# A change to a kernel

A Trainium2 kernel in raw Bass. Each change is traced through the code before it is run; then its result is given, and at the end why.

## The inputs

From the reference program:

~~~python
kernel_name = 'mk_gnn_resnorm_d4_gnn_r32_fb7b30'
~~~

The reference program's inputs, by name, type and shape:

~~~text
x: float32 [3125, 128]
src: int32 [103125]
dst: int32 [103125]
edge_attr_6: float32 [103125, 6]
edge_weight: float32 [103125]
L0_gnn_W1: float32 [128, 128]
L0_gnn_b1: float32 [128]
L0_gnn_W2: float32 [128, 128]
L0_gnn_b2: float32 [128]
L0_gnn_Wres: float32 [128, 128]
L0_gnn_bres: float32 [128]
L1_gnn_W1a: float32 [128, 128]
L1_gnn_b1a: float32 [128]
L1_gnn_W1b: float32 [128, 128]
L1_gnn_b1b: float32 [128]
L1_gnn_W2a: float32 [128, 128]
L1_gnn_b2a: float32 [128]
L1_gnn_W2b: float32 [128, 128]
L1_gnn_b2b: float32 [128]
L2_gnn_W: float32 [128, 128]
L2_gnn_bias: float32 [128]
L2_gnn_W_phi: float32 [128, 128]
L3_gnn_W: float32 [128, 128]
L3_gnn_b: float32 [128]
L3_gnn_We: float32 [6, 128]
L3_gnn_be: float32 [128]
~~~

## The kernel

This version passes the check below. Parts that the changes do not touch are left out, as marked.

~~~python
from contextlib import ExitStack
import concourse.bass as bass
from concourse import mybir
F32 = mybir.dt.float32
F16 = mybir.dt.float16
BF16 = mybir.dt.bfloat16
I32 = mybir.dt.int32
ALU = mybir.AluOpType
ACT = mybir.ActivationFunctionType
AX = mybir.AxisListType.X
NODES = 3125
EDGES = 103125
D = 128
NP = 125
NC = NODES // NP
SLOTS = 64
PAIRS = (NC + 1) // 2
BT4 = 4
BLOCK = 256
NBLK = -(-(EDGES + SLOTS) // BLOCK)
EP = NBLK * BLOCK
FE = 8
LO = 2 * NC
STEP_AT = (0, 32, 64, 96, NP)
STEPS = len(STEP_AT) - 1
BT = 4
UT = 2 * BT
UNITS = -(-NP // UT)
LAST_T = NP - UT * (UNITS - 1)
UNITS_TO = (4, 8, 12, UNITS)
PAIR_COLS = 128
SLOTS3 = 3
LAST_BANK = 6
SUM_BANK = 7
GRP = 4
GROUPS = -(-NC // GRP)
GCOL = GRP * NP
CG = 5
KCH = 5
W_KS = ((0, 12), (12, NC))
ROUNDS = 8
EPS_LN = 1e-5
GAMMA = 0.1
EPS_STEP = 0.1
WEIGHT_MAX = 1000.0
X_MAX = 60.0
X_SCALE = 1024.0
L1_MAX = 1.0
TILES = EP // 128
ORDERED = -(-EDGES // 128)
ROUND_MAGIC = 1.5 * 2 ** 23
def chunks_of(g):
    return min(GRP, NC - GRP * g)
def layer_of(r):
    return [0, 1, 1, 2, 2, 2, 2, 3][r]
def build_program(nc, x, edge_pairs, edge_w, dst_blocks, edge_feats, w, out):
    ctx = ExitStack()
    with ctx:
        def sb(name, shape, dt=F32):
            return ctx.enter_context(nc.sbuf_tensor(name, shape, dt))
        def sem(name):
            return ctx.enter_context(nc.semaphore(name))
        count_mats = nc.dram_tensor("count_mats", (PAIRS, 128, NC * 2 * NP), F16).ap()
        weight_mats = nc.dram_tensor("weight_mats", (PAIRS, 128, NC * 2 * NP), F32).ap()
        table = nc.dram_tensor("edge_table", (EP, 3), F32).ap()
        ps = ctx.enter_context(nc.psum_tensor("ps", [128, 8, 512], F32))
        ident = sb("ident", [128, 128])
# ... lines 68 to 70 left out
        XT = sb("XT", [D, NODES])
        parts_even = sb("parts_even", [NP, 2, NC, D], F16)
        S8 = sb("S8", [NP, NC, FE])
        dinv = sb("dinv", [NP, NC])
        degr = sb("degr", [NP, NC])
        dval = sb("dval", [NP, NC + 1])
        eps_col = sb("eps_col", [128, 1])
        one_col = sb("one_col", [128, 1])
        inv_n = sb("inv_n", [NP, NC])
        self_hi = sb("self_hi", [NP, NC])
        self_lo = sb("self_lo", [NP, NC])
        Wn = {k: sb("sb_" + k, [D, D]) for k in ("L0_W1", "L0_W2", "L0_Wres", "L3_W")}
        WT = {k: sb("sbT_" + k, [D, D]) for k in ("L1_W1a", "L1_W1b", "L1_W2a", "L1_W2b", "L2_W", "L2_Wphi")}
        W8 = sb("W8", [FE, D])
        be_row = sb("be_row", [1, D])
        bcol = sb("bcol", [D, 3])
        brow = sb("brow", [NP, 5, D])
        stats = sb("stats", [NP, 2, GRP, 6])
        mv = sb("mv", [NP, 2, GRP, 2])
        std = sb("std", [NP, 2, GRP])
        rstd = sb("rstd", [NP, 2, GRP])
        ptrf = sb("ptrf", [NP, NC])
        blkf = sb("blkf", [NP, NC])
        blki = sb("blki", [NP, NC], I32)
        ptr3 = sb("ptr3", [NP, NC], I32)
        ptr8 = sb("ptr8", [NP, NC], I32)
        flags = sb("flags", [128, 5])
        mode = sb("mode", [1, 1], I32)
        ARENA = 155520
        arena = sb("arena", [128, ARENA // 4])
        def at(off, parts, shape, dt=F32):
            size = 4 if dt in (F32, I32) else 2
            n = 1
            for s in shape:
                n *= s
            assert off % 4 == 0 and off + n * size <= ARENA, (off, shape)
            v = arena[0:parts, off // 4:off // 4 + -(-n * size // 4)]
            if dt != F32:
                v = v.bitcast(dt)[:, 0:n]
            names = "abcde"[:len(shape)]
            if len(shape) > 1:
                v = v.rearrange(f"p ({' '.join(names)}) -> p {' '.join(names)}",
                                **{names[i]: shape[i] for i in range(1, len(shape))})
            return v
# ... lines 115 to 118 left out
        before = at(0, NBLK // BT4, [BT4, NC, NP], F16)
# ... lines 120 to 131 left out
        after = at(91232, 128, [ORDERED], I32)
        STG_C = NC * 2 * NP
# ... lines 134 to 136 left out
        STEP_MAX = max(z - a for a, z in zip(STEP_AT, STEP_AT[1:]))
# ... lines 138 to 144 left out
        w_c = at(129704, 128, [PAIRS, NP, 2, 2], F16)
        attrs = [at(147328 + 2048 * i, NP, [SLOTS, FE]) for i in range(3)]
        slot_no = at(153472, NP, [SLOTS])
        slot_used = at(153728, NP, [SLOTS])
        w_max = at(153984, NP, [NC // CG])
        l1_max = at(154004, 128, [6])
        RING = 4
        ring_c = [at(25000 * i, 128, [2, NC, 2 * NP], F16) for i in range(RING)]
        ring_w = [at(50000 * (i // 2) + (24000 if i % 2 else 0), 128, [2, W_KS[i % 2][1] - W_KS[i % 2][0], 2 * NP])
                  for i in range(RING)]
        T1 = [at(100000 + 2000 * i, D, [GCOL]) for i in range(2)]
        T2 = [at(104000 + 2000 * i, D, [GCOL]) for i in range(2)]
        Y = [at(108000 + 2048 * i, NP, [GRP, D]) for i in range(2)]
        Z = [at(112096 + 2048 * i, NP, [GRP, D]) for i in range(2)]
        parts_odd = at(116192, NP, [2, NC, D], F16)
        Cn = at(128992, NP, [GROUPS * GRP, D])
        inv_deg = at(128992, D, [GROUPS, GRP * D])
        S8T = [at(143328 + 2000 * i, FE, [GCOL]) for i in range(2)]
        g_hot = [at(12500 * i, 128, [NODES]) for i in range(2)]
        g_sum = at(25000, 128, [NODES])
        g_node = at(37500, 128, [NODES])
        g_pairs = at(50000, 128, [TILES, 2], I32)
        g_dst = at(56464, 128, [TILES])
        g_feats = at(59696, 128, [TILES, FE])
        g_rows = at(116192, NP, [NC, D])
        g_x = [at(85552 + 512 * i, 128, [D]) for i in range(2)]
        g_f8 = [at(86576 + 32 * i, 128, [FE]) for i in range(2)]
        g_idx = [at(86640 + 4 * i, 128, [1], I32) for i in range(2)]
        g_zero = at(86656, 128, [128])
        h_dram = nc.dram_tensor("h_rows", (NODES, D), F32).ap()
        def parts(r):
            return parts_odd if r % 2 else parts_even
        def rows32(r):
            if r % 2:
                return at(116192, NP, [NC, D])
            return parts_even[:, :, :, :].rearrange("p a c f -> p (a c f)").bitcast(F32).rearrange("p (c f) -> p c f", f=D)
        consts = sem("consts")
        x_in = sem("x_in")
        first_in = sem("first_in")
        w_in = sem("w_in")
        first_ps = sem("first_ps")
        blk_ok = sem("blk_ok")
        dblk_in = [sem(f"dblk_in{i}") for i in range(NC // CG)]
        ptr_ok = sem("ptr_ok")
        sd_in = [sem(f"sd_in{i}") for i in range(NC // CG)]
        attrs_in = [sem(f"attrs_in{i}") for i in range(3)]
        attrs_ok = sem("attrs_ok")
        node_no_ok = sem("node_no_ok")
        before_ok = sem("before_ok")
        table_in = sem("table_in")
        table_ok = sem("table_ok")
        table_out = sem("table_out")
        rec_ok = sem("rec_ok")
        col_ps = sem("col_ps")
        col_ok = sem("col_ok")
        wt_ps = sem("wt_ps")
        wt_ok = sem("wt_ok")
        deg_ok = sem("deg_ok")
        sq_ok = sem("sq_ok")
        xt_ps = sem("xt_ps")
# ... lines 205 to 208 left out
        dve_chain = sem("dve_chain")
# ... lines 210 to 237 left out
        s1_done = sem("s1_done")
        t2_ready = sem("t2_ready")
        s2_done = sem("s2_done")
# ... lines 241 to 254 left out
        SUMS_PAD = 5
        OUT_PAD = 4
        def by_mode(eng, fast, general):
            eng.wait_ge(mode_ok, 1)
            m = eng.value_load(mode[0:1, 0:1], min_val=0, max_val=384)
            with eng.If(m == 0):
                fast()
            with eng.Else():
                general()
        block = ctx.enter_context(nc.Block())
        @block.sync
        def _(sp):
# ... lines 267 to 278 left out
            for i, k in enumerate(("L0_b2", "L0_bres", "L1_b1b", "L1_b2b", "L2_bias")):
                sp.dma_start(brow[:, i, :], w[k].rearrange("(o d) -> o d", o=1).to_broadcast([NP, D])).then_inc(w_in, 16)
            sp.wait_ge(consts, 2)
            sp.dma_start(W8[0:1, :], w["L3_b"].rearrange("(o d) -> o d", o=1)).then_inc(w_in, 16)
            sp.dma_start(W8[2:FE, :], w["L3_We"]).then_inc(w_in, 16)
            sp.dma_start(be_row[:, :], w["L3_be"].rearrange("(o d) -> o d", o=1)).then_inc(w_in, 16)
            flat = dst_blocks.rearrange("a b -> (a b)")
            for i, t in enumerate((here, after)):
                sp.dma_start(t, flat[i:i + 128 * ORDERED].rearrange("(p t) -> p t", p=128)).then_inc(order_in, 16)
            sp.wait_ge(table_ok, 1)
            sp.dma_start(table.rearrange("(p t) c -> p t c", t=TILES), t_rows).then_inc(table_out, 16)
            def store_out(g):
                q = GROUPS * (ROUNDS - 1) + g
                sp.wait_ge(y_ready, g + 1)
                n = chunks_of(g)
                sp.dma_start(out.rearrange("(p c) f -> p c f", c=NC)[:, GRP * g:GRP * g + n, :],
                             Z[q % 2][:, 0:n, :]).then_inc(y_out[g % 2], 16)
            def stores():
                for g in range(GROUPS):
                    store_out(g)
                sp.wait_ge(y_out[0], 16 * ((GROUPS + 1) // 2))
                sp.wait_ge(y_out[1], 16 * (GROUPS // 2))
            def general():
                sp.dma_start(g_pairs, edge_pairs.rearrange("(p t) c -> p t c", t=TILES)).then_inc(g_in, 16)
                sp.dma_start(g_feats, edge_feats.rearrange("(p t) c -> p t c", t=TILES)).then_inc(g_in, 16)
                stores()
# ... lines 305 to 331 left out
        def _(pool):
# ... lines 333 to 342 left out
            nc.gpsimd.iota(self_lo[:, :], [[1, NC]], base=1, channel_multiplier=0,
                           allow_small_or_imprecise_dtypes=True)
            nc.gpsimd.memset(W8[:, :], 0.0).then_inc(consts, 1)
            pool.wait_ge(consts, 1)
            nc.gpsimd.affine_select(out=ident[:, :], in_=ident[:, :], compare_op=ALU.not_equal, fill=1.0,
# ... lines 348 to 365 left out
            def general():
                nc.gpsimd.iota(g_node, [[1, NC], [NC, NP]], base=0, channel_multiplier=0,
                               allow_small_or_imprecise_dtypes=True)
                nc.gpsimd.memset(g_zero, 0.0).then_inc(g_consts, 1)
                pool.wait_ge(g_in, 32)
                for r in range(ROUNDS):
                    if r:
                        pool.wait_ge(parts_ready, GROUPS * r)
                        pool.dma_start(h_dram.rearrange("(p c) f -> p c f", c=NC), g_rows).then_inc(g_stored, 16)
                        pool.wait_ge(g_stored, 16 * r)
                    with pool.Fori(0, TILES // 2) as i:
                        for j in range(2):
                            tile = TILES * r + 2 * i + j
                            pool.wait_ge(g_used, tile + TILES + 1)
                            nc.gpsimd.tensor_copy(g_idx[j], g_pairs[:, bass.ds(2 * i + j, 1), 0]).then_inc(g_idx_ok, 1)
                            pool.wait_ge(g_idx_ok, tile + 1)
                            pool.sem_inc(g_idx_seen, 1)
                            nc.gpsimd.indirect_dma_start(g_x[j], None, h_dram if r else x,
                                                         bass.IndirectOffsetOnAxis(g_idx[j], 0)).then_inc(g_x_in[j], 16)
            def fast():
                feats_v = edge_feats.rearrange("(a b) t -> a (b t)", b=SLOTS)
                for c in range(NC):
                    if c >= 3:
                        pool.wait_ge(attrs_ok, c - 2)
                    nc.gpsimd.indirect_dma_start(attrs[c % 3].rearrange("p s t -> p (s t)"), None, feats_v,
                                                 bass.IndirectOffsetOnAxis(ptr8[:, c:c + 1], 1)).then_inc(attrs_in[c % 3], 16)
            by_mode(pool, fast, general)
        @block.vector
        def _(dve):
            v = nc.vector
            chain = [0]
            def link(ins):
                ins.then_inc(dve_chain, 1)
                chain[0] += 1
                dve.wait_ge(dve_chain, chain[0])
# ... lines 401 to 418 left out
            dve.wait_ge(x_in, 16)
            link(v.tensor_reduce(flags[0:NP, 4:5], Xn[:, :, :].rearrange("p c f -> p (c f)"), AX, ALU.max,
                                 apply_absolute_value=True))
            link(v.tensor_scalar(flags[0:NP, 4:5], flags[0:NP, 4:5], X_MAX, None, ALU.is_gt))
            dve.wait_ge(round_ok, 1)
            v.scalar_tensor_tensor(parts_even[:, 1], Xn[:, :, :], X_SCALE, parts_even[:, 0], ALU.mult,
                                   ALU.subtract).then_inc(parts0_ok, 1)
            dve.wait_ge(wt_ps, len(WT))
            for i, k in enumerate(WT):
                src = ps[:, 4 + i // 4, (i % 4) * D:(i % 4) * D + D]
                if k == "L2_W":
                    link(v.tensor_tensor(WT[k][:, :], src, raw_w[:, i, :], ALU.subtract))
                    link(v.scalar_tensor_tensor(WT[k][:, :], ident[:, :], -GAMMA, WT[k][:, :], ALU.mult, ALU.add))
                else:
                    link(v.tensor_copy(WT[k][:, :], src))
            link(v.tensor_tensor(W8[0:1, :], W8[0:1, :], be_row[:, :], ALU.add))
            link(v.tensor_tensor(Wn["L0_Wres"][:, :], Wn["L0_Wres"][:, :], ident[:, :], ALU.add))
            link(v.tensor_tensor(brow[:, 0, :], brow[:, 0, :], brow[:, 1, :], ALU.add))
            v.memset(stats[:, :, :, :], 0.0).then_inc(wt_ok, 1)
            dve.wait_ge(wt_ok, 1)
            ins = v.memset(l1_max, 0.0)
            link(ins)
            for i, k in enumerate(("L1_W1a", "L1_W1b", "L1_W2a", "L1_W2b")):
                v.tensor_reduce(l1_max[:, i:i + 1], WT[k][:, :], AX, ALU.max, apply_absolute_value=True)
            v.tensor_reduce(l1_max[:, 4:5], bcol[:, 1:3], AX, ALU.max, apply_absolute_value=True)
            link(v.tensor_reduce(l1_max[0:1, 5:6], brow[0:1, 2, :], AX, ALU.max, apply_absolute_value=True))
            link(v.tensor_reduce(flags[:, 3:4], l1_max, AX, ALU.max))
            link(v.tensor_scalar(flags[:, 3:4], flags[:, 3:4], L1_MAX, None, ALU.is_gt))
            for i in range(NC // CG):
                cs = slice(CG * i, CG * i + CG)
                dve.wait_ge(dblk_in[i], 16 * CG)
                link(v.tensor_tensor(cmp2[:, cs], dblk[:, cs], d_c[:, cs].to_broadcast([NP, CG, BLOCK]), ALU.is_lt))
                link(v.tensor_reduce(ptrf[:, cs], cmp2[:, cs], AX, ALU.add))
                link(v.scalar_tensor_tensor(ptrf[:, cs], blkf[:, cs], float(BLOCK), ptrf[:, cs], ALU.mult, ALU.add))
                link(v.tensor_scalar(ptrf[:, cs], ptrf[:, cs], float(EP - SLOTS), None, ALU.min))
                v.tensor_scalar(ptr3[:, cs], ptrf[:, cs], 3.0, None, ALU.mult)
                v.tensor_scalar(ptr8[:, cs], ptrf[:, cs], float(FE), None, ALU.mult).then_inc(ptr_ok, 1)
            last = SLOTS - 1
            v.memset(code_base[0:64], -2.0)
# ... lines 458 to 484 left out
            link(v.tensor_scalar(flags[0:NP, 2:3], flags[0:NP, 2:3], WEIGHT_MAX, None, ALU.is_gt))
            v.tensor_reduce(flags[:, 0:1], flags[:, :], AX, ALU.max).then_inc(flag_ok, 1)
            v.tensor_reduce(S8[:, :, 0], cntR[:, 0:NC, :], AX, ALU.add)
            link(v.tensor_reduce(S8[:, :, 1], w_slots, AX, ALU.add))
            def degrees():
                link(v.tensor_scalar(inv_n[:, :], S8[:, :, 0], 1.0, None, ALU.max))
                link(v.reciprocal(inv_n[:, :], inv_n[:, :]))
                v.tensor_scalar(degr[:, :], S8[:, :, 1], 1.0, None, ALU.add).then_inc(deg_ok, 1)
            degrees()
            dve.wait_ge(flag_ps, 1)
            v.tensor_copy(mode[:, :], ps[0:1, 6, 0:1]).then_inc(mode_ok, 1)
            def produce(q, u):
                t0, n, b = STEP_AT[u], STEP_AT[u + 1] - STEP_AT[u], u % 2
                eq = hot_lo[b][:, 0:n, 0:LO].rearrange("p t (a j) -> p t a j", j=2)
                def code(cols, wide):
                    return cols.rearrange("p q t j -> p (q t) j").unsqueeze(2).to_broadcast([128, n, wide // 2, 2])
                def numbers(row, wide):
                    return row.rearrange("p (a j) -> p a j", j=2).unsqueeze(1).to_broadcast([128, n, wide // 2, 2])
                used = UNITS_TO[u - 2] - (UNITS if u < 2 else 0)
                dve.wait_ge(sums_ok, UNITS * q + used + SUMS_PAD)
                v.tensor_tensor(eq, numbers(iota_lo, LO), code(lo_c[:, bass.ds(q, 1), t0:t0 + n, :], LO),
                                ALU.is_equal).then_inc(eq_ok, 1)
                v.tensor_tensor(hot_hi[b][:, 0:n, :].rearrange("p t (a j) -> p t a j", j=2), numbers(iota_hi, 128),
                                code(hi_c[:, bass.ds(q, 1), t0:t0 + n, :], 128), ALU.is_equal)
                dve.wait_ge(eq_ok, STEPS * q + u + 1)
                for k in range(2):
                    to = hot_lo[b][:, 0:n, LO + LO * k:2 * LO + LO * k].rearrange("p t (a j) -> p t a j", j=2)
                    ins = v.tensor_tensor(to, eq, code(w_c[:, bass.ds(q, 1), t0:t0 + n, k, :], LO), ALU.mult)
                ins.then_inc(hots_ok, 1)
# ... lines 514 to 528 left out
            def split(r, g, n, src, general):
                if general:
                    if r and g == 0:
                        dve.wait_ge(g_stored, 16 * r)
                    v.tensor_copy(g_rows[:, GRP * g:GRP * g + n, :], src).then_inc(parts_ready, 1)
                    dve.wait_ge(parts_ready, GROUPS * r + g + 1)
                    return
                to = parts(r + 1)
                cs = slice(GRP * g, GRP * g + n)
                link(v.tensor_copy(to[:, 0, cs, :], src))
                v.tensor_tensor(to[:, 1, cs, :], src, to[:, 0, cs, :], ALU.subtract).then_inc(parts_ready, 1)
            def scaled(r, g, n, src, z, scale, general):
                if general:
                    link(v.tensor_tensor(z, src, scale, ALU.mult))
                    split(r, g, n, z, True)
                else:
                    v.tensor_tensor(rows32(r + 1)[:, GRP * g:GRP * g + n, :], src, scale, ALU.mult).then_inc(parts_ready, 1)
            def first_sum(q, general):
                r, g = divmod(q, GROUPS)
# ... lines 548 to 562 left out
                if q >= 2:
                    dve.wait_ge(s2_done, q - 1)
                if r in (1, 2):
                    dve.wait_ge(rep_ok, g + 1)
                    dve.wait_ge(xt_ready, GROUPS * (r - 1) + g + 1)
                if layer_of(r) == 0:
                    v.tensor_tensor(t1, xt, pa, ALU.add).then_inc(t1_ready, 1)
                elif layer_of(r) == 1:
                    inv = inv_deg[:, g, 0:n]
# ... lines 572 to 576 left out
                    link(v.tensor_tensor(t1, pa, inv, ALU.mult))
                    v.tensor_tensor(t1, t1, xt, ALU.add).then_inc(t1_ready, 1)
                elif layer_of(r) == 3 and not general:
                    dve.wait_ge(xt_ready, GROUPS * (r - 1) + g + 1)
# ... lines 581 to 583 left out
            def finish(q, general):
                r, g = divmod(q, GROUPS)
                i, n = q % 2, chunks_of(g)
                cs = slice(GRP * g, GRP * g + n)
                y, z, xn = Y[i][:, 0:n, :], Z[i][:, 0:n, :], Xn[:, cs, :]
                pb = ps[0:NP, 2 + i, :].rearrange("p (c f) -> p c f", f=D)[:, 0:n, :]
                pc = ps[0:NP, 4 + i, :].rearrange("p (c f) -> p c f", f=D)[:, 0:n, :]
                scale = dinv[:, cs].unsqueeze(2).to_broadcast([NP, n, D])
                def bias(k):
                    return brow[:, k:k + 1, :].to_broadcast([NP, n, D])
                dve.wait_ge(s2_done, q + 1)
                if r == 0:
                    v.tensor_tensor(y, pc, bias(0), ALU.add).then_inc(s2_read, 1)
                    dve.wait_ge(s2_read, q + 1)
                    layer_norm(xn, y, i, n).then_inc(v_ready, 1)
                    dve.wait_ge(v_ready, q + 1)
                    split(r, g, n, xn, general)
                elif r == 1:
                    if g >= 2:
                        dve.wait_ge(s3_done, q - 1)
                    v.tensor_tensor(y, pc, bias(2), ALU.add).then_inc(s2_read, 1)
                    dve.wait_ge(s2_read, q + 1)
                    v.tensor_scalar(y, y, 0.0, None, ALU.max).then_inc(v_ready, 1)
                    dve.wait_ge(v_ready, q + 1)
                    split(r, g, n, y, general)
                elif r == 2:
                    dve.wait_ge(s3_done, q - 1)
                    v.tensor_tensor(y, pc, bias(3), ALU.add).then_inc(s2_read, 1)
                    dve.wait_ge(s2_read, q + 1)
                    link(v.scalar_tensor_tensor(y, y, 0.0, xn, ALU.max, ALU.add))
                    layer_norm(xn, y, i, n).then_inc(v_ready, 1)
                    dve.wait_ge(v_ready, q + 1)
                    v.tensor_copy(Cn[:, cs, :], xn)
                    scaled(r, g, n, xn, z, scale, general)
                elif layer_of(r) == 2:
                    cn = Cn[:, cs, :]
                    link(v.tensor_tensor(y, pb, scale, ALU.mult))
                    v.tensor_tensor(y, y, pc, ALU.add).then_inc(s2_read, 1)
                    dve.wait_ge(s2_read, q + 1)
                    v.tensor_tensor(y, y, bias(4), ALU.add).then_inc(pre_tanh, 1)
                    dve.wait_ge(tanh_ok, q - 3 * GROUPS + 1)
                    if r < 6:
                        v.scalar_tensor_tensor(cn, z, EPS_STEP, cn, ALU.mult, ALU.add).then_inc(v_ready, 1)
                        dve.wait_ge(v_ready, q + 1)
                        scaled(r, g, n, cn, z, scale, general)
                    else:
                        link(v.scalar_tensor_tensor(cn, z, EPS_STEP, cn, ALU.mult, ALU.add))
                        link(v.tensor_tensor(y, cn, xn, ALU.add))
                        layer_norm(xn, y, i, n).then_inc(v_ready, 1)
                        dve.wait_ge(v_ready, q + 1)
                        split(r, g, n, xn, general)
                else:
                    v.scalar_tensor_tensor(y, pc, 0.0, xn, ALU.max, ALU.add).then_inc(s2_read, 1)
                    dve.wait_ge(s2_read, q + 1)
                    if g >= 2:
                        dve.wait_ge(y_out[g % 2], 16 * (g // 2))
                    layer_norm(z, y, i, n).then_inc(y_ready, 1)
            def attributes(c):
                buf = attrs[c % 3]
                link(v.tensor_scalar(slot_used, slot_no, S8[:, c, 0:1], None, ALU.is_lt))
                dve.wait_ge(attrs_in[c % 3], 16 * (c // 3 + 1))
                link(v.tensor_tensor(buf, buf, slot_used.unsqueeze(2).to_broadcast([NP, SLOTS, FE]), ALU.mult))
                v.tensor_reduce(S8[:, c, 2:FE], buf[:, :, 2:FE].rearrange("p s f -> p f s"), AX, ALU.add).then_inc(attrs_ok, 1)
            def fast():
                dve.wait_ge(iotas, 1)
                dve.wait_ge(col_ok, 16)
                with dve.Fori(0, PAIRS) as q:
                    for u in range(STEPS):
                        produce(q, u)
                dve.wait_ge(sq_ok, 1)
                link(v.reciprocal(dinv[:, :], degr[:, :]))
                dve.wait_ge(xt0_ok, GROUPS)
                for q in range(ROUNDS * GROUPS):
                    first_sum(q, False)
                    finish(q, False)
                    if layer_of(q // GROUPS) == 2 and q - 3 * GROUPS < NC:
                        attributes(q - 3 * GROUPS)
            def general():
                dve.wait_ge(g_in, 32)
                dve.wait_ge(col_ok, 16)
                dve.wait_ge(g_consts, 1)
                link(v.tensor_copy(g_dst, g_pairs[:, :, 1]))
                def one_hots(a, m):
                    with dve.Fori(0, TILES // 2) as i:
                        for j in range(2):
                            tile = bass.ds(2 * i + j, 1)
                            dve.wait_ge(g_used, TILES * a + 2 * i + j + 1)
                            if a == 0:
                                v.tensor_copy(g_f8[j], g_feats[:, tile, :].rearrange("p a f -> p (a f)"))
                            v.tensor_scalar(g_hot[j], g_node, g_dst[:, tile], g_feats[:, tile, m],
                                            ALU.is_equal, ALU.mult).then_inc(g_hot_ok, 1)
                def take(a, n_part):
                    dve.wait_ge(g_used, TILES * (a + 1) + 2)
                    for g in range(GROUPS):
                        n = chunks_of(g) * NP
                        ins = v.tensor_copy(g_sum[0:n_part, GCOL * g:GCOL * g + n], ps[0:n_part, g, 0:n])
                    ins.then_inc(g_taken, 1)
                    dve.wait_ge(g_taken, a + 1)
                one_hots(0, 0)
                take(0, FE)
                dve.wait_ge(g_s8_ps, 1)
                link(v.tensor_copy(S8[:, :, :], ps[0:NP, 7, 0:NC * FE].rearrange("p (c f) -> p c f", f=FE)))
                dve.wait_ge(sq_ok, 1)
                degrees()
                dve.wait_ge(sq_ok, 2)
                link(v.reciprocal(dinv[:, :], degr[:, :]))
                dve.wait_ge(xt0_ok, GROUPS)
                for r in range(ROUNDS):
                    one_hots(r + 1, 1 if layer_of(r) == 2 else 0)
                    take(r + 1, 128)
                    for q in range(GROUPS * r, GROUPS * r + GROUPS):
                        first_sum(q, True)
                        finish(q, True)
            def count_again(path):
                def run():
                    at_branch = chain[0], lns[0]
                    path()
                    chain[0], lns[0] = at_branch
                return run
            by_mode(dve, count_again(fast), count_again(general))
        @block.scalar
        def _(act):
            s = nc.scalar
            for g in range(GROUPS):
                n = chunks_of(g) * NP
                act.wait_ge(xt_ps, g + 1)
                s.activation(XT[:, GCOL * g:GCOL * g + n], ps[:, 6 + g % 2, 0:n], ACT.Copy).then_inc(xt0_ok, 1)
            act.wait_ge(x_in, 16)
            s.activation(parts_even[:, 0], Xn[:, :, :], ACT.Copy, scale=X_SCALE).then_inc(round_ok, 1)
            for b in range(16):
                g, k = divmod(b, 4)
                n = min(4, PAIRS - 4 * g)
                act.wait_ge(col_ps, b + 1)
                src = ps[:, b % 4, 0:n * NP].rearrange("p (q t) -> p q t", t=NP).unsqueeze(3).to_broadcast([128, n, NP, 2])
                if k == 1:
# ... lines 719 to 722 left out
                ins.then_inc(col_ok, 1)
            act.wait_ge(deg_ok, 1)
            s.activation(degr[:, :], degr[:, :], ACT.Sqrt).then_inc(sq_ok, 1)
            def relu_bias(q):
                r, g = divmod(q, GROUPS)
                n = chunks_of(g) * NP
                act.wait_ge(s1_done, q + 1)
                if q >= 2:
                    act.wait_ge(s2_done, q - 1)
                s.activation(T2[q % 2][:, 0:n], ps[:, 2 + q % 2, 0:n], ACT.Relu if r == 0 else ACT.Identity,
                             bias=bcol[:, r:r + 1]).then_inc(t2_ready, 1)
            def columns(q):
                r, g = divmod(q, GROUPS)
                n = chunks_of(g) * NP
                act.wait_ge(s3_done, q + 1)
                s.activation(XT[:, GCOL * g:GCOL * g + n], ps[:, 6 + q % 2, 0:n], ACT.Copy).then_inc(xt_ready, 1)
            def fast():
                def sums_of(u, weight):
                    if u == UNITS - 1:
                        src = ps[:, LAST_BANK, 0:LAST_T * 2 * LO].rearrange("p (t m j) -> p m t j", t=LAST_T, j=2)
                    else:
                        bank = 2 * (u % SLOTS3)
                        src = ps[:, bank:bank + 2, :].rearrange("p b (t m j) -> p m (b t) j", t=BT, j=2)
                    return src[:, NC * weight:NC * weight + NC]
                def leave(q, odd, u):
                    n = 2 * (LAST_T if u == UNITS - 1 else UT)
                    cols = slice(2 * UT * u, 2 * UT * u + n)
                    act.wait_ge(sums_ok, UNITS * q + u + 1 + SUMS_PAD)
                    s.activation(stg_c[odd][:, :, cols].rearrange("p k (t j) -> p k t j", j=2), sums_of(u, 0),
                                 ACT.Copy).then_inc(counts_out, 1)
                    s.activation(stg_w[odd][:, :, cols].rearrange("p k (t j) -> p k t j", j=2), sums_of(u, 1),
                                 ACT.Copy).then_inc(weights_out, 1)
                def sum_out(q):
                    act.wait_ge(agg0_done, q + 3)
                    s.activation(sum0[:, bass.ds(q * (2 * NP), 2 * NP)].rearrange("p (j t) -> p j t", j=2),
                                 ps[:, SUM_BANK, 0:2 * NP].rearrange("p (t j) -> p j t", j=2), ACT.Copy,
                                 scale=1.0 / X_SCALE).then_inc(sum0_out, 1)
                def pair(q, odd, first=False):
                    act.wait_ge(stg_free, q + 1)
                    act.wait_ge(agg0_done, q + 1)
                    for u in range(UNITS):
                        leave(q, odd, u)
                    if not first:
                        sum_out(q - 1)
                act.sem_inc(sum0_out, 1)
                pair(0, 0, first=True)
                with act.Fori(1, PAIRS, 2) as q:
                    pair(q, 1)
                    pair(q + 1, 0)
                sum_out(PAIRS - 1)
                after_build(False)
            def general():
                act.wait_ge(deg_ok, 2)
                s.activation(degr[:, :], degr[:, :], ACT.Sqrt).then_inc(sq_ok, 1)
                after_build(True)
            def after_build(general):
                def take_degrees(g):
                    n = chunks_of(g) * NP
                    act.wait_ge(rep_ps, g + 1)
                    s.activation(inv_deg[:, g, 0:n], ps[:, g % 2, 0:n], ACT.Copy).then_inc(rep_ok, 1)
                if general:
                    for g in range(GROUPS):
                        take_degrees(g)
                lns = [0]
                for q in range(ROUNDS * GROUPS):
                    r, g = divmod(q, GROUPS)
                    i, n = q % 2, chunks_of(g)
                    if r < 3:
                        relu_bias(q)
                    if r == 0 and not general:
                        take_degrees(g)
                    if r == 7:
                        act.wait_ge(s1_done, q + 1)
                        if g >= 2:
                            act.wait_ge(s2_done, q - 1)
                        s.activation(S8T[i][:, 0:n * NP], ps[0:FE, 2 + i, 0:n * NP], ACT.Copy).then_inc(t2_ready, 1)
                    if not general and 1 <= q and (q - 1) // GROUPS < 7:
                        columns(q - 1)
                    if layer_of(r) == 2:
                        act.wait_ge(pre_tanh, q - 3 * GROUPS + 1)
                        s.activation(Z[i][:, 0:n, :], Y[i][:, 0:n, :], ACT.Tanh).then_inc(tanh_ok, 1)
                    if r in (0, 2, 6, 7):
                        lns[0] += 1
                        act.wait_ge(var_ready, lns[0])
                        s.activation(std[:, i, 0:n], mv[:, i, 0:n, 1], ACT.Sqrt, bias=eps_col[0:NP, :]).then_inc(std_ready, 1)
                    if general and r < 6:
                        columns(q)
            by_mode(act, fast, general)
        @block.tensor
        def _(pe):
# ... lines 813 to 828 left out
            for i, k in enumerate(WT):
                t.transpose(ps[:, 4 + i // 4, (i % 4) * D:(i % 4) * D + D], raw_w[:, i, :], ident[:, :]).then_inc(wt_ps, 1)
            for b in range(16):
                g, k = divmod(b, 4)
                if k == 0:
                    pe.wait_ge(rec_ok, -(-min(8 * g + 8, NC) // CG))
                if b >= 4:
                    pe.wait_ge(col_ok, b - 3)
                else:
                    pe.wait_ge(ptr_ok, 1)
                for j in range(min(4, PAIRS - 4 * g)):
                    q = 4 * g + j
                    ins = t.transpose(ps[:, b % 4, j * NP:j * NP + NP],
                                      rec[k][:, 2 * q:2 * q + 2, :].rearrange("p c s -> p (c s)"), ident[0:NP, 0:NP])
                ins.then_inc(col_ps, 1)
            def product1(q, general=False):
                r, g = divmod(q, GROUPS)
                n = chunks_of(g)
                bank = 2 + q % 2
                if q >= 2:
                    if r <= 2 or q - 2 < 3 * GROUPS:
                        pe.wait_ge(t2_ready, q - 1)
                    elif q - 2 < 7 * GROUPS:
                        pe.wait_ge(s2_read, q - 1)
                    else:
                        pe.wait_ge(t2_ready, q - 1 - 4 * GROUPS)
                if r < 3:
                    if r or general:
                        pe.wait_ge(t1_ready, q + 1)
                    lhs = (Wn["L0_W1"], WT["L1_W1a"], WT["L1_W2a"])[r]
                    rhs = T1[q % 2][:, 0:n * NP] if r or general else sum0[:, GCOL * g:GCOL * g + n * NP]
                    t.matmul(ps[:, bank, 0:n * NP], lhs[:, :], rhs, start=True, stop=True).then_inc(s1_done, 1)
                elif layer_of(r) == 2:
                    pe.wait_ge(t1_ready, q + 1)
                    for c in range(n):
                        ins = t.matmul(ps[0:NP, bank, c * D:c * D + D], T1[q % 2][:, c * NP:c * NP + NP],
                                       WT["L2_Wphi"][:, :], start=True, stop=True)
                    ins.then_inc(s1_done, 1)
                else:
                    if not general:
                        pe.wait_ge(attrs_ok, NC)
                    for c in range(n):
                        ins = t.transpose(ps[0:FE, bank, c * NP:c * NP + NP], S8[:, GRP * g + c, :], ident[0:NP, 0:NP])
                    ins.then_inc(s1_done, 1)
            def product2(q):
                r, g = divmod(q, GROUPS)
                n = chunks_of(g)
                if q >= 2:
                    pe.wait_ge(s2_read, q - 1)
                if r < 3:
                    pe.wait_ge(t2_ready, q + 1)
                if r == 7:
                    pe.wait_ge(t1_ready, q + 1)
                    pe.wait_ge(t2_ready, q + 1 - 4 * GROUPS)
                if layer_of(r) == 2:
                    pe.wait_ge(xt_ready, GROUPS * (r - 1) + g + 1)
                for c in range(n):
                    o = ps[0:NP, 4 + q % 2, c * D:c * D + D]
                    cols = slice(c * NP, c * NP + NP)
                    xt = XT[:, GCOL * g + c * NP:GCOL * g + c * NP + NP]
                    if r == 0:
                        terms = [(T2[q % 2][:, cols], Wn["L0_W2"]), (xt, Wn["L0_Wres"])]
                    elif layer_of(r) == 1:
                        terms = [(T2[q % 2][:, cols], WT["L1_W1b" if r == 1 else "L1_W2b"])]
                    elif layer_of(r) == 2:
                        terms = [(xt, WT["L2_W"])]
                    else:
                        terms = [(T1[q % 2][:, cols], Wn["L3_W"]), (S8T[q % 2][:, cols], W8)]
                    for i, (a, b) in enumerate(terms):
                        ins = t.matmul(o, a, b[:, :], start=(i == 0), stop=(i == len(terms) - 1))
                ins.then_inc(s2_done, 1)
            def transposes(q):
                r, g = divmod(q, GROUPS)
                pe.wait_ge(v_ready, q + 1)
                if q >= 2:
                    pe.wait_ge(xt_ready, q - 1)
                for c in range(chunks_of(g)):
                    k = GRP * g + c
                    src = Y[q % 2][:, c, :] if r == 1 else Cn[:, k, :] if 3 <= r < 6 else Xn[:, k, :]
                    ins = t.transpose(ps[:, 6 + q % 2, c * NP:c * NP + NP], src, ident[0:NP, 0:NP])
                ins.then_inc(s3_done, 1)
            def need_parts(r, g, k_end):
                if g == 0:
                    if r == 0:
                        pe.wait_ge(parts0_ok, 1)
                    else:
                        pe.wait_ge(parts_ready, GROUPS * (r - 1) + -(-k_end // GRP))
            def aggregate(q):
                r, g = divmod(q, GROUPS)
# ... lines 918 to 936 left out
                def weight_steps(slot, m, ks):
                    for k in ks:
                        if n == GCOL:
                            rhs = slot[:, :, k - W_KS[m][0], :]
                        else:
                            rhs = slot[:, 0, k - W_KS[m][0], 0:2 * NP:2]
                        ins = t.matmul(o, xs[:, k, :], rhs, start=(k == 0), stop=(k == NC - 1))
                    return ins
                def earlier_1():
                    if q >= 1:
                        product1(q - 1)
                    if q >= 2 and (q - 2) // GROUPS < 7:
                        transposes(q - 2)
                def earlier_2():
                    if q >= 1:
                        product2(q - 1)
# ... lines 953 to 971 left out
                else:
# ... lines 973 to 985 left out
                    need_parts(r, g, NC)
                    count_steps(slot, 4 * KCH, False).then_inc(item_used, 1)
            pe.wait_ge(flag_ok, 1)
            pe.wait_ge(xt0_ok, GROUPS)
            t.matmul(ps[0:1, 6, 0:1], flags[:, 0:1], one_col[:, :], start=True, stop=True).then_inc(flag_ps, 1)
            def spread_degrees(g):
                if g >= 2:
                    pe.wait_ge(rep_ok, g - 1)
                for c in range(chunks_of(g)):
                    k = GRP * g + c
                    ins = t.matmul(ps[:, g % 2, c * NP:c * NP + NP], inv_n[:, k:k + 1].to_broadcast([NP, 128]),
                                   ident[0:NP, 0:NP], start=True, stop=True)
                ins.then_inc(rep_ps, 1)
            def fast():
                pe.wait_ge(wt_ok, 1)
                pe.wait_ge(parts0_ok, 1)
                pe.sem_inc(sums_ok, SUMS_PAD)
                pe.sem_inc(weights_out, OUT_PAD)
                pe.sem_inc(agg0_done, 2)
                def sum_counts(q, odd, ks):
                    o = ps[:, SUM_BANK, 0:2 * NP]
                    for k in ks:
                        if k == 0:
                            pe.wait_ge(sum0_out, q + 1)
                        for j in range(2):
                            ins = t.matmul(o, parts_even[:, j, k, :], stg_c[odd][0:NP, k, :],
                                           start=(k == 0 and j == 0), stop=(k == NC - 1 and j == 1),
                                           skip_group_check=True)
                        if k == NC - 1:
                            ins.then_inc(agg0_done, 1)
                def places(u):
                    if u == UNITS - 1:
                        return [(LAST_BANK, 2 * LO, LAST_T)]
                    return [(2 * (u % SLOTS3) + i, PAIR_COLS, BT) for i in range(2)]
                def pair(q, odd, first=False):
                    for u in range(UNITS):
# ... lines 1022 to 1026 left out
                        for i, (bank, wide, n) in enumerate(places(u)):
                            for e in range(n):
                                o = wide * e
                                T = UT * u + BT * i + e - STEP_AT[step]
# ... lines 1031 to 1062 left out
            def general():
                pe.wait_ge(wt_ok, 1)
                pe.wait_ge(col_ok, 16)
                pe.wait_ge(g_consts, 1)
                pe.sem_inc(g_used, 2)
                def sums(a, lhs, n_part, own_rows):
                    for g in range(GROUPS):
                        n = chunks_of(g) * NP
                        t.matmul(ps[0:n_part, g, 0:n], g_zero[:, 0:n_part], g_node[:, GCOL * g:GCOL * g + n],
                                 start=True, stop=False, skip_group_check=True)
                    if own_rows:
                        for c in range(NC):
                            o = (c % GRP) * NP
                            t.matmul(ps[:, c // GRP, o:o + NP], g_rows[:, c, :], ident[0:NP, 0:NP],
                                     start=False, stop=False, skip_group_check=True)
                    with pe.Fori(0, TILES // 2) as i:
                        for j in range(2):
                            pe.wait_ge(g_hot_ok, TILES * a + 2 * i + j + 1)
                            if a:
                                pe.wait_ge(g_x_in[j], 8 * TILES * (a - 1) + 16 * i + 16)
                            for g in range(GROUPS):
                                n = chunks_of(g) * NP
                                ins = t.matmul(ps[0:n_part, g, 0:n], lhs[j], g_hot[j][:, GCOL * g:GCOL * g + n],
                                               start=False, stop=False, skip_group_check=True)
                            ins.then_inc(g_used, 1)
                pe.wait_ge(parts0_ok, 1)
                sums(0, g_f8, FE, False)
                pe.wait_ge(g_taken, 1)
                for c in range(NC):
                    ins = t.transpose(ps[0:NP, 7, c * FE:c * FE + FE], g_sum[0:FE, c * NP:c * NP + NP], ident[0:FE, 0:FE])
                ins.then_inc(g_s8_ps, 1)
                pe.wait_ge(deg_ok, 2)
                for g in range(GROUPS):
                    spread_degrees(g)
                pe.wait_ge(rep_ok, GROUPS)
                for r in range(ROUNDS):
                    if r:
                        pe.wait_ge(s2_read, GROUPS * r)
                        pe.wait_ge(xt_ready, GROUPS * min(r, 6))
                        pe.wait_ge(parts_ready, GROUPS * r)
                    sums(r + 1, g_x, 128, layer_of(r) == 2)
                    pe.wait_ge(g_taken, r + 2)
                    for q in range(GROUPS * r, GROUPS * r + GROUPS):
                        product1(q, general=True)
                        product2(q)
                        if r < 6:
                            transposes(q)
            by_mode(pe, fast, general)
_WEIGHTS = {
# ... lines 1112 to 1118 left out
def kernel(**inputs):
# ... lines 1120 to 1138 left out
    aps = {k: nc.dram_tensor("in_" + k, a.shape, mybir.dt.from_np(a.dtype), kind="ExternalInput").ap()
           for k, a in arrays.items()}
    out = nc.dram_tensor("out", (NODES, D), F32, kind="ExternalOutput").ap()
# ... lines 1142 to 1146 left out
~~~

## The check

Each version is built for the chip and then run in the instruction-level simulator with its race detector on. The run must end, and the outputs must be finite and agree with the reference within bounds. A version can fail by a data race, a semaphore race, a deadlock, NaN or inf, wrong values, a read of memory that it has not written, or a refusal by the build. The simulator fills memory that was never written with NaN and refuses most reads of bytes that still belong to an earlier tile.

## Change 1, to the kernel above

~~~diff
--- before.py
+++ after.py
@@ -20,6 +20,7 @@
 NBLK = -(-(EDGES + SLOTS) // BLOCK)
 EP = NBLK * BLOCK
 FE = 8
+BATCH = 128 // FE
 LO = 2 * NC
 STEP_AT = (0, 32, 64, 96, NP)
 STEPS = len(STEP_AT) - 1
@@ -39,6 +40,7 @@
 KCH = 5
 W_KS = ((0, 12), (12, NC))
 ROUNDS = 8
+S8_REST = FE * (NC - BATCH)
 EPS_LN = 1e-5
 GAMMA = 0.1
 EPS_STEP = 0.1
@@ -83,6 +85,9 @@
         WT = {k: sb("sbT_" + k, [D, D]) for k in ("L1_W1a", "L1_W1b", "L1_W2a", "L1_W2b", "L2_W", "L2_Wphi")}
         W8 = sb("W8", [FE, D])
         be_row = sb("be_row", [1, D])
+        W8_rep = sb("W8_rep", [128, D])
+        eights = sb("eights", [FE, 128])
+        own_chunk = sb("own_chunk", [128, BATCH])
         bcol = sb("bcol", [D, 3])
         brow = sb("brow", [NP, 5, D])
         stats = sb("stats", [NP, 2, GRP, 6])
@@ -159,7 +164,8 @@
         parts_odd = at(116192, NP, [2, NC, D], F16)
         Cn = at(128992, NP, [GROUPS * GRP, D])
         inv_deg = at(128992, D, [GROUPS, GRP * D])
-        S8T = [at(143328 + 2000 * i, FE, [GCOL]) for i in range(2)]
+        S8T = at(143328, 128, [2, NP])
+        W8_by_chunk = at(144328, 128, [BATCH, D])
         g_hot = [at(12500 * i, 128, [NODES]) for i in range(2)]
         g_sum = at(25000, 128, [NODES])
         g_node = at(37500, 128, [NODES])
@@ -189,6 +195,10 @@
         sd_in = [sem(f"sd_in{i}") for i in range(NC // CG)]
         attrs_in = [sem(f"attrs_in{i}") for i in range(3)]
         attrs_ok = sem("attrs_ok")
+        w8_ps = sem("w8_ps")
+        w8_ok = sem("w8_ok")
+        s8_ps = sem("s8_ps")
+        s8_ok = sem("s8_ok")
         node_no_ok = sem("node_no_ok")
         before_ok = sem("before_ok")
         table_in = sem("table_in")
@@ -431,6 +441,9 @@
                     link(v.scalar_tensor_tensor(WT[k][:, :], ident[:, :], -GAMMA, WT[k][:, :], ALU.mult, ALU.add))
                 else:
                     link(v.tensor_copy(WT[k][:, :], src))
+            v.tensor_copy(eights[:, :].rearrange("p (c f) -> p c f", f=FE),
+                          ident[0:FE, 0:FE].unsqueeze(1).to_broadcast([FE, BATCH, FE]))
+            v.tensor_reduce(own_chunk[:, :], ident[:, :].rearrange("p (c f) -> p c f", f=FE), AX, ALU.add)
             link(v.tensor_tensor(W8[0:1, :], W8[0:1, :], be_row[:, :], ALU.add))
             link(v.tensor_tensor(Wn["L0_Wres"][:, :], Wn["L0_Wres"][:, :], ident[:, :], ALU.add))
             link(v.tensor_tensor(brow[:, 0, :], brow[:, 0, :], brow[:, 1, :], ALU.add))
@@ -644,9 +657,15 @@
                 dve.wait_ge(attrs_in[c % 3], 16 * (c // 3 + 1))
                 link(v.tensor_tensor(buf, buf, slot_used.unsqueeze(2).to_broadcast([NP, SLOTS, FE]), ALU.mult))
                 v.tensor_reduce(S8[:, c, 2:FE], buf[:, :, 2:FE].rearrange("p s f -> p f s"), AX, ALU.add).then_inc(attrs_ok, 1)
+            def spread_w8():
+                v.tensor_tensor(W8_by_chunk, W8_rep[:, :].unsqueeze(1).to_broadcast([128, BATCH, D]),
+                                own_chunk[:, :].unsqueeze(2).to_broadcast([128, BATCH, D]), ALU.mult).then_inc(w8_ok, 1)
             def fast():
                 dve.wait_ge(iotas, 1)
                 dve.wait_ge(col_ok, 16)
+                dve.wait_ge(w8_ps, 1)
+                link(v.tensor_copy(W8_rep[:, :], ps[:, SUM_BANK, 0:D]))
+                dve.sem_inc(w8_ok, 1)
                 with dve.Fori(0, PAIRS) as q:
                     for u in range(STEPS):
                         produce(q, u)
@@ -658,6 +677,8 @@
                     finish(q, False)
                     if layer_of(q // GROUPS) == 2 and q - 3 * GROUPS < NC:
                         attributes(q - 3 * GROUPS)
+                        if q - 3 * GROUPS == NC - 1:
+                            spread_w8()
             def general():
                 dve.wait_ge(g_in, 32)
                 dve.wait_ge(col_ok, 16)
@@ -688,6 +709,10 @@
                 dve.wait_ge(sq_ok, 2)
                 link(v.reciprocal(dinv[:, :], degr[:, :]))
                 dve.wait_ge(xt0_ok, GROUPS)
+                dve.wait_ge(w8_ps, 1)
+                link(v.tensor_copy(W8_rep[:, :], ps[:, SUM_BANK, 0:D]))
+                dve.sem_inc(w8_ok, 1)
+                spread_w8()
                 for r in range(ROUNDS):
                     one_hots(r + 1, 1 if layer_of(r) == 2 else 0)
                     take(r + 1, 128)
@@ -791,11 +816,10 @@
                         relu_bias(q)
                     if r == 0 and not general:
                         take_degrees(g)
-                    if r == 7:
-                        act.wait_ge(s1_done, q + 1)
-                        if g >= 2:
-                            act.wait_ge(s2_done, q - 1)
-                        s.activation(S8T[i][:, 0:n * NP], ps[0:FE, 2 + i, 0:n * NP], ACT.Copy).then_inc(t2_ready, 1)
+                    if r == 7 and g == 0:
+                        act.wait_ge(s8_ps, 1)
+                        s.activation(S8T[:, 0, :], ps[:, 3, 0:NP], ACT.Copy)
+                        s.activation(S8T[0:S8_REST, 1, :], ps[0:S8_REST, 3, NP:2 * NP], ACT.Copy).then_inc(s8_ok, 1)
                     if not general and 1 <= q and (q - 1) // GROUPS < 7:
                         columns(q - 1)
                     if layer_of(r) == 2:
@@ -850,8 +874,6 @@
                         pe.wait_ge(t2_ready, q - 1)
                     elif q - 2 < 7 * GROUPS:
                         pe.wait_ge(s2_read, q - 1)
-                    else:
-                        pe.wait_ge(t2_ready, q - 1 - 4 * GROUPS)
                 if r < 3:
                     if r or general:
                         pe.wait_ge(t1_ready, q + 1)
@@ -864,12 +886,13 @@
                         ins = t.matmul(ps[0:NP, bank, c * D:c * D + D], T1[q % 2][:, c * NP:c * NP + NP],
                                        WT["L2_Wphi"][:, :], start=True, stop=True)
                     ins.then_inc(s1_done, 1)
-                else:
+                elif g == 0:
                     if not general:
                         pe.wait_ge(attrs_ok, NC)
-                    for c in range(n):
-                        ins = t.transpose(ps[0:FE, bank, c * NP:c * NP + NP], S8[:, GRP * g + c, :], ident[0:NP, 0:NP])
-                    ins.then_inc(s1_done, 1)
+                    flat = S8[:, :, :].rearrange("p c f -> p (c f)")
+                    t.transpose(ps[:, bank, 0:NP], flat[:, 0:128], ident[0:NP, 0:NP])
+                    t.transpose(ps[0:S8_REST, bank, NP:2 * NP], flat[:, 128:128 + S8_REST],
+                                ident[0:NP, 0:NP]).then_inc(s8_ps, 1)
             def product2(q):
                 r, g = divmod(q, GROUPS)
                 n = chunks_of(g)
@@ -879,7 +902,14 @@
                     pe.wait_ge(t2_ready, q + 1)
                 if r == 7:
                     pe.wait_ge(t1_ready, q + 1)
-                    pe.wait_ge(t2_ready, q + 1 - 4 * GROUPS)
+                    pe.wait_ge(s8_ok, 1)
+                    pe.wait_ge(w8_ok, 2)
+                    for lo, hi, m in ((0, min(n, max(0, BATCH - GRP * g)), 0), (min(n, max(0, BATCH - GRP * g)), n, 1)):
+                        if hi > lo:
+                            rows, k = (128, GRP * g + lo) if m == 0 else (S8_REST, GRP * g + lo - BATCH)
+                            t.matmul(ps[0:NP, 4 + q % 2, lo * D:hi * D], S8T[0:rows, m, :],
+                                     W8_by_chunk[0:rows, k:k + hi - lo, :].rearrange("p c f -> p (c f)"),
+                                     start=True, stop=False, skip_group_check=True)
                 if layer_of(r) == 2:
                     pe.wait_ge(xt_ready, GROUPS * (r - 1) + g + 1)
                 for c in range(n):
@@ -893,9 +923,10 @@
                     elif layer_of(r) == 2:
                         terms = [(xt, WT["L2_W"])]
                     else:
-                        terms = [(T1[q % 2][:, cols], Wn["L3_W"]), (S8T[q % 2][:, cols], W8)]
+                        terms = [(T1[q % 2][:, cols], Wn["L3_W"])]
                     for i, (a, b) in enumerate(terms):
-                        ins = t.matmul(o, a, b[:, :], start=(i == 0), stop=(i == len(terms) - 1))
+                        ins = t.matmul(o, a, b[:, :], start=(i == 0 and r != 7), stop=(i == len(terms) - 1),
+                                       skip_group_check=(r == 7))
                 ins.then_inc(s2_done, 1)
             def transposes(q):
                 r, g = divmod(q, GROUPS)
@@ -996,9 +1027,13 @@
                     ins = t.matmul(ps[:, g % 2, c * NP:c * NP + NP], inv_n[:, k:k + 1].to_broadcast([NP, 128]),
                                    ident[0:NP, 0:NP], start=True, stop=True)
                 ins.then_inc(rep_ps, 1)
+            def spread_w8():
+                t.matmul(ps[:, SUM_BANK, 0:D], eights[:, :], W8[:, :],
+                         start=True, stop=True).then_inc(w8_ps, 1)
             def fast():
                 pe.wait_ge(wt_ok, 1)
                 pe.wait_ge(parts0_ok, 1)
+                spread_w8()
                 pe.sem_inc(sums_ok, SUMS_PAD)
                 pe.sem_inc(weights_out, OUT_PAD)
                 pe.sem_inc(agg0_done, 2)
@@ -1095,6 +1130,8 @@
                 for g in range(GROUPS):
                     spread_degrees(g)
                 pe.wait_ge(rep_ok, GROUPS)
+                spread_w8()
+                pe.wait_ge(w8_ok, 1)
                 for r in range(ROUNDS):
                     if r:
                         pe.wait_ge(s2_read, GROUPS * r)
~~~

### Trace

**1. The diff, hunk by hunk.**
- Constants: `BATCH` = 128//8 = 16 and `S8_REST` = 8·(25−16) = 72.
- New SBUF tensors: `W8_rep` [128,128], `eights` [8,128], `own_chunk` [128,16].
- Arena: `S8T` becomes one [128 | 2,125] view at 143328. `W8_by_chunk` [128 | 16,128] is new at 144328.
- Four semaphores: `w8_ps`, `w8_ok`, `s8_ps`, `s8_ok`.
- DVE preamble: builds `eights` and `own_chunk`.
- DVE `spread_w8`, called in fast after `attributes(24)` and in general before the rounds. Both paths first copy bank 7 into `W8_rep`.
- ACT round 7: two copies from bank 3 at g = 0 replace seven copies.
- PE `product1`, round 7: two transposes at g = 0 only. The `t2_ready` wait and the `s1_done` increments go.
- PE `product2`, round 7: one wide matmul opens the bank, then `L3_W` accumulates.
- PE `spread_w8` writes bank 7 in both paths.

**2. Is the new algebra right?** `eights[f, 8c+f']` is 1 where f = f', so `matmul(ps[:, SUM_BANK, 0:D], eights, W8)` leaves `W8[p%8]` on row p. `own_chunk[p,c]` sums `ident[p, 8c:8c+8]`, which is 1 only where p//8 = c. Thus `W8_by_chunk[p,c,:]` is `W8[p%8]` for p//8 = c, else 0. `flat` puts S8 (c,f) at column 8c+f, so row 8c+f of `S8T[:,0,:]` is chunk c, feature f. For `m` = 1, row 8(c−16)+f pairs with k = c−16. The product is the old K = 8 product padded with finite zeros.

**3. Index ranges.** At g = 0, min(4,16) = 4 gives range (0,4) with k = 0; the second range is empty. At g = 3, 16−12 = 4 gives (0,4), k = 12..15. At g = 4 the first range is empty and the second is (0,4), k = 0. At g = 6, n = 1, k = 24−16 = 8, rows 72, chunk 8 on rows 64..71. The output is at most 512 fp32 columns, one bank. All in bounds.

**4. Does the accumulation keep its partial sums?** The wide matmul has `start=True` over columns 0..n·128 on partitions 0..124. Each later `matmul(o, a, b, start=(i == 0 and r != 7), ...)` covers a slice of those columns with start false. The Trainium skill's page "PSUM — Partial Sum Buffer" says a matmul without `first_mm` adds where the bit is set, and a `first_mm` clears the bank's bits. Only one start occurs per bank per q, so the adds land. Bank reuse is held by `pe.wait_ge(s2_read, q - 1)`, still at the top of `product2`.

**5. Is `W8_by_chunk` over live bytes?** It spans 144328 to 144328+8192 = 152520. The attrs buffers span 147328 to 153472, so it covers attrs[0], attrs[1] and part of attrs[2] (from 151424). `slot_no` at 153472 is clear. In fast, `spread_w8` follows `attributes(24)` (q = 45, r = 6, g = 3). The last gathers are c = 22, 23, 24 into buffers 1, 2, 0, and each `attributes(c)` waited for its full `attrs_in`. No later gather exists. The last reader, `v.tensor_reduce(S8[:, c, 2:FE], buf...)`, is directly in front of the write with no link. This is read-then-write on one queue. The page "VectorE: DVE Perf Modes" describes a drain before the next op starts; its warning concerns a read after a write, where data may be stale. Here the earlier op's operands are consumed before the later op's outputs, so the order holds. In general the gathers are never issued, so those bytes have no DMA.

**6. Build-phase residents of 143328..152520.** Several arena views are left out. Their readers belong to the preamble or to the `produce` phase. In fast the writes come in rounds 6 and 7, after `s2_done` of earlier rounds; in general they come after `col_ok` 16 and the mode branch. `inv_deg` and `Cn` end at 128992+14336 = 143328, exactly at `S8T`; `S8T` ends at 144328. No overlap.

**7. Bank 7 in fast.** PE passes `xt0_ok` ≥ 7 before the flag matmul, so ACT's reads of banks 6 and 7 are over before `spread_w8()`. PE then does not wait for DVE's read. Can `sum_counts` overwrite bank 7 first? It waits `sum0_out` ≥ 1, which ACT raises freely, so that alone does not protect it. But its operand `stg_c` comes from ACT's `leave`, which waits `sums_ok` for PE sums over hots. DVE makes the hots only after `link(v.tensor_copy(W8_rep[:, :], ps[:, SUM_BANK, 0:D]))` has completed. PE's own wait on `hots_ok` is in a left-out line of `pair`; with that consumer chain the copy precedes. `places` uses only banks 0 to 6.

**8. Bank 7 in general.** DVE copies S8 from bank 7 with a link before `degrees()`; PE waits `deg_ok` 2, then `spread_w8()`, then `pe.wait_ge(w8_ok, 1)`. The `sem_inc` follows the linked copy. Ordered. DVE reaches `w8_ps` after `sq_ok` 2 and `xt0_ok`, neither of which needs it: no cycle.

**9. Operands of the early matmul.** `eights` and `own_chunk` are unlinked, but later linked instructions on the in-order DVE and `wt_ok` follow; both PE paths wait `wt_ok` 1. The addition to `W8[0:1]` is linked before that. `w8_ok` reaches 1 by `sem_inc`, then 2 by the multiply, in DVE order; only one path runs.

**10. Bank 3 and round 7.** At q = 49, bank = 2+1 = 3; ACT reads bank 3. PE waits `s2_read` 48, so `finish(47)` has read bank 3. For q > 49 `product1` writes nothing, so dropping the `t2_ready` wait exposes no write. The transposes write [128,125] and [72,125], and ACT reads exactly those; `s8_ok` sits on the second copy, after the first in FIFO order.

**11. Removed increments.** Printed waits on `s1_done` are in `relu_bias` (r < 3) and the removed ACT block; on `t2_ready`, q < 23 and r < 3 remain. `first_sum` is partly left out, but its printed T1 protection is `s2_done`. ACT at q = 49 waits `s8_ps` where it waited `s1_done` 50 before: `product1(49)` precedes `transposes(48)` in `earlier_1`, and `finish(48)`'s Sqrt was served in ACT's trip 48. No cycle.

**12. Space.** Growth is 512+512+64 = 1088 bytes per partition. The printed named tensors come to about 36.8 KB, the arena to 155520; with the buffer of `Xn` (13336), which is inferred, near 205.6 KB. With 1088 it is about 206.7 KB against about 212,800. The left-out lines prevent an exact total, so a small doubt remains.

**13. Weighing.** No fault follows from the printed lines. The riskiest access is DVE's multiply over the attrs buffers, closed by the `attrs_in` wait in `attributes` and DVE order; next is bank 7 in fast, closed by the linked `W8_rep` copy ahead of `produce`. The forecast is that the version passes, with residual doubt about space and left-out waits.

Verdict before the run: it passes the check (chance of passing: 82 in 100).

### Result

The version failed with a data race.

~~~text
RaceCondition: Single-core race (core 0)
WRITE(arena) without proper synchronization with prior op READ(arena) which is DVE instruction #916, but this WRITE is only synchronized with DVE instructions through #915.
Prior Instruction I-2494 : DVE TensorReduce wait:S[dve_chain]>=236 out=[dt.float32@S8_set+194:[[200, 125], [1, 6]]] in=[dt.float32@arena_set+36834:[[38880, 125], [1, 6], [8, 64]]] op=AluOpType.add axis=AxisListType.X  update:S[attrs_ok]++1
Current Instruction I-2495 : DVE TensorTensor out=[dt.float32@arena_set+36082:[[38880, 128], [1, 2048]]] in=[dt.float32@W8_rep_set:[[128, 128], [0, 16], [1, 128]], dt.float32@own_chunk_set:[[16, 128], [1, 16], [0, 128]]] op=AluOpType.mult  update:S[w8_ok]++1
~~~

## Trying a fix

The message sets the multiply I-2495 in DVE's `spread_w8` against the reduce I-2494. The READ starts at arena word 36834, byte 147336, which is column 2 of `attrs[0]`: chunk 24, since 24 % 3 = 0. The WRITE starts at word 36082, byte 144328, and its 2048 words run to 152520, over that buffer. The `link` before the reduce, `dve_chain` 236, covers DVE only through #915. The reduce itself, #916, increments `attrs_ok`, but no DVE wait counts it before the multiply. The call `spread_w8()` added after `attributes(24)` therefore overwrites bytes whose read is not known to be complete; queue order is no completion wait. The repair must wait for all `NC` increments of `attrs_ok`. It belongs at the fast call, because general never calls `attributes`. Its own multiply follows a linked copy.

~~~diff
--- before.py
+++ after.py
@@ -679,4 +679,5 @@
                         attributes(q - 3 * GROUPS)
                         if q - 3 * GROUPS == NC - 1:
+                            dve.wait_ge(attrs_ok, NC)
                             spread_w8()
             def general():
~~~

`attrs_ok` rises once per `attributes` call, so 25 means the reduce of chunk 24 and every earlier DVE read is complete. All 25 increments are already issued when DVE waits, so no deadlock arises, and no space is added. The remaining risk is round 7, which may not have been checked before the stop: the `S8T` copies, the wide matmul and its accumulation. The printed waits on `s8_ps`, `s8_ok` and `w8_ok` order these, so a pass is likely. Chance of passing: 88 in 100.

The patched version passed the check.

The run confirms that the added wait removes the reported pair and that round 7 shows no further fault in the simulator; the patched version was not run on a chip. The patch cures the fault: 25 counts the last reduce, the one not yet waited for. It gives up only the chance for the multiply to start before that reduce completes, and keeps the whole change. The printed code shows no second place to mend.

## Why change 1 failed

The rule is the checker's: a DVE write over bytes that an earlier DVE instruction reads needs an explicit drain or a wait that covers that reader's completion, for instance on its own increment or on that of a later DVE compute instruction. Before the change the two `S8T` buffers ended at 147328, where the attrs buffers begin, so no printed DVE write followed the last reduce into its bytes.

Harm on a chip is unclear. The VectorE page has the next op wait for the pipe to empty, unless it is not held; it measures stale reads after writes.

The trace in hindsight. Step 5 went wrong. It named the exact pair, "directly in front of the write with no link", then closed it with "Here the earlier op's operands are consumed before the later op's outputs, so the order holds." That was assumed from the drain. The cited page calls the drain a start-to-start gap, not a data-visibility fence, and adds that a next op that is not held starts earlier; the step mentioned only the warning about stale reads and left the second point out.

The printed code showed the gap. `link` is `then_inc` plus `dve.wait_ge`. In `attributes`, the rewrite of `slot_used` follows its linked reader, and the Pool gathers wait on `attrs_ok` before they refill a buffer. The new write reused the same bytes with no such wait. Step 13 repeated the error by naming "DVE order" as part of what closes the access; the `attrs_in` wait covers only the DMA's write.

When a change lays a new Vector-engine output over a buffer that an earlier Vector instruction reads, look for an explicit drain or a wait that covers that reader's completion, such as one on its own increment or on that of a compute instruction after it on the same queue; under this checker, adjacency on the queue does not order the pair.
